# A change to a kernel

A Trainium2 kernel in Tile for eight cores. Each change is traced through the code before it is run; then its result is given, and at the end why.

## The inputs

From the reference program:

~~~python
kernel_name = 'mk_xattn_ffn_d1_seqx_r4_16de3d'
~~~

The reference program's inputs, by name, type and shape, before any split over the cores:

~~~text
x: bfloat16 [4, 512, 512]
ctx_2048: bfloat16 [4, 1024, 512]
mask_1xSxS2_ff0: bfloat16 [1, 512, 1024]
L0_xattn_Wq: bfloat16 [512, 2048]
L0_xattn_bq: bfloat16 [2048]
L0_xattn_Wk: bfloat16 [512, 512]
L0_xattn_bk: bfloat16 [512]
L0_xattn_Wv: bfloat16 [512, 512]
L0_xattn_bv: bfloat16 [512]
L0_xattn_Wo: bfloat16 [2048, 512]
L0_xattn_qn_w: bfloat16 [128]
L0_xattn_kn_w: bfloat16 [128]
L0_ffn_w_gate: bfloat16 [2048, 512]
L0_ffn_w_up: bfloat16 [2048, 512]
L0_ffn_w_down: bfloat16 [512, 2048]
~~~

## The kernel

This version passes the check below.

~~~python
import math
from contextlib import ExitStack
import concourse.bass as bass
import concourse.tile as tile
from concourse import mybir
from concourse.libnrt import (
    PhysicalAddress,
    get_dma_mask_from_physical,
    logical_to_physical_core_id,
)
from concourse.masks import make_identity
F32 = mybir.dt.float32
BF16 = mybir.dt.bfloat16
I32 = mybir.dt.int32
I16 = mybir.dt.int16
ALU = mybir.AluOpType
ACT = mybir.ActivationFunctionType
AX = mybir.AxisListType
ENG = mybir.EngineType
GROUPS = [list(range(8))]
MAGIC = 12582912.0
BMAGIC = 192.0
FFN_ELEMS = 2048 * 512
W_LIMIT = 4.0
M_LIMIT = 20.0
VW = 130
VOFF = 2048
KVW = VOFF + 16 * VW
PARTS = [(0, 256), (256, 384), (384, 512)]
def input_shard_spec():
    ab = ("core_a", "core_b")
    all8 = ("core_a", "core_b", "hbm")
    return {
        "x": (ab, "hbm", None),
        "ctx_2048": (ab, "hbm", None),
        "mask_1xSxS2_ff0": (None, "hbm", None),
        "L0_ffn_w_gate": (all8, None),
        "L0_ffn_w_up": (all8, None),
        "L0_ffn_w_down": (None, all8),
    }
def kernel(tc: tile.TileContext, ins: dict, outs: list) -> None:
    nc = tc.nc
    x, ctx, mask = ins["x"], ins["ctx_2048"], ins["mask_1xSxS2_ff0"]
    Wq, Wk, Wv, Wo = (ins["L0_xattn_" + n] for n in ("Wq", "Wk", "Wv", "Wo"))
    bq, bk, bv = (ins["L0_xattn_" + n] for n in ("bq", "bk", "bv"))
    qn, kn = ins["L0_xattn_qn_w"], ins["L0_xattn_kn_w"]
    wg, wu, wd = (ins["L0_ffn_" + n] for n in ("w_gate", "w_up", "w_down"))
    out = outs[0]
    with ExitStack() as es:
        cp = es.enter_context(tc.tile_pool(name="const", bufs=1))
        wp = es.enter_context(tc.tile_pool(name="work", bufs=2))
        ps = es.enter_context(tc.tile_pool(name="ps", bufs=1, space=bass.MemoryType.PSUM))
        def ps_s():
            return ps.tile([128, 2, 512], F32, name="s", tag="s", bufs=2)
        def ps_o(shape=(128, 512), dt=F32):
            return ps.tile(list(shape), dt, name="o", tag="o", bufs=3)
        def ps_t(shape=(128, 8, 128), dt=BF16):
            return ps.tile(list(shape), dt, name="t", tag="t", bufs=1)
        def w2k(name):
            return wp.tile([128, 4, 256], BF16, name=name, tag="pe", bufs=4)
        def pm2k(name):
            return wp.tile([128, 4, 256], BF16, name=name, tag="pm", bufs=3)
        def f4k(shape, name):
            return wp.tile(list(shape), F32, name=name, tag="f4", bufs=4)
        def t1k(shape, name):
            return wp.tile(list(shape), BF16, name=name, tag="t1", bufs=4)
        es.enter_context(tc.manual_schedule(engines={ENG.PE, ENG.Activation, ENG.DVE, ENG.SP}))
        wk_s = cp.tile([128, 4, 512], BF16, name="wk_s")
        wv_s = cp.tile([128, 4, 512], BF16, name="wv_s")
        x_n = cp.tile([128, 2, 512], BF16, name="x_n")
        wq_s = cp.tile([128, 4, 2048], BF16, name="wq_s", tag="b16")
        m_n = cp.tile([128, 2, 2, 512], BF16, name="m_n", tag="m4")
        w_n = [cp.tile([128, 1024], BF16, name=f"w_n{i}") for i in range(3)]
        vec_n = cp.tile([26, 128], BF16, name="vec_n")
        def row(v):
            return v[:].rearrange("(h d) -> h d", d=128)
        ctxT = cp.tile([128, 4, 512], BF16, name="ctxT", tag="cT")
        em = cp.tile([128, 8, 256], BF16, name="em", tag="c4")
        xl = cp.tile([128, 2, 512], BF16, name="xl")
        xT = cp.tile([128, 2, 4, 128], BF16, name="xT")
        wk_v = Wk[:, :].rearrange("(c p) n -> p c n", p=128)
        nc.scalar.dma_start(out=wk_s[:, 0, :], in_=wk_v[:, 0, :])
        nc.scalar.dma_start(out=wk_s[:, 1, :], in_=wk_v[:, 1, :])
        nc.scalar.dma_start(out=wk_s[:, 2:4, :], in_=wk_v[:, 2:4, :])
        nc.scalar.dma_start(out=vec_n[24:25, :], in_=row(qn))
        nc.gpsimd.dma_start(out=vec_n[0:16, :], in_=row(bq))
        nc.gpsimd.dma_start(out=vec_n[20:24, :], in_=row(bv))
        nc.gpsimd.dma_start(out=vec_n[16:20, :], in_=row(bk))
        nc.gpsimd.dma_start(out=vec_n[25:26, :], in_=row(kn))
        nc.scalar.preload_act_table_set("natural_log_exp_and_others")
        for lo, hi in ((0, 1), (1, 4)):
            nc.sync.dma_start_transpose(out=ctxT[:, lo:hi, :], in_=ctx[0, :, lo * 128:hi * 128])
        nc.sync.dma_start(out=x_n[:], in_=x[0, :, :].rearrange("(t p) n -> p t n", p=128))
        nc.sync.dma_start(out=wv_s[:], in_=Wv[:, :].rearrange("(c p) n -> p c n", p=128))
        wq_v = Wq[:, :].rearrange("(c p) n -> p c n", p=128)
        def load_wq(g):
            nc.sync.dma_start(out=wq_s[:, :, g * 512:(g + 1) * 512], in_=wq_v[:, :, g * 512:(g + 1) * 512])
        load_wq(0)
        half = nc.sync.partition_id() % 2
        for b, lo in enumerate((half * 512, (1 - half) * 512)):
            nc.sync.dma_start_transpose(out=em[:, b * 4:(b + 1) * 4, :], in_=mask[0, :, bass.ds(lo, 512)])
        ident = cp.tile([128, 128], BF16, name="ident")
        make_identity(nc, ident[:])
        onesm = cp.tile([128, 128], BF16, name="onesm")
        nc.vector.memset(onesm[:], 1.0 / 128.0)
        onesf = cp.tile([128, 128], F32, name="onesf")
        nc.vector.memset(onesf[:], 1.0)
        neghalf = cp.tile([128, 1], F32, name="neghalf")
        nc.vector.memset(neghalf[:], -0.5)
        eps6 = cp.tile([128, 1], F32, name="eps6")
        nc.vector.memset(eps6[:], 1e-6)
        eps5 = cp.tile([128, 1], F32, name="eps5")
        nc.vector.memset(eps5[:], 1e-5)
        magic = cp.tile([128, 1], F32, name="magic")
        nc.vector.memset(magic[:], MAGIC)
        lnsc = cp.tile([128, 1], F32, name="lnsc")
        nc.vector.memset(lnsc[:], -0.5 * math.log(128.0))
        kv = [cp.tile([128, KVW], BF16, name=f"kv{i}") for i in range(2)]
        def kT(j):
            return kv[j][:, 0:2048].rearrange("p (g e) -> p g e", g=4)
        def vv(j):
            return kv[j][:, VOFF:KVW].rearrange("p (t g c) -> p t g c", t=4, g=4)
        nc.gpsimd.memset(vv(0)[:, :, :, 128:130], 1.0)
        warm = ps_t((128, 128), F32)
        def warm_up(n):
            for _ in range(n):
                nc.tensor.matmul(warm[:], lhsT=onesm[:], rhs=onesm[:], start=True, stop=True)
        warm_up(22)
        st = cp.tile([128, 2, 6], F32, name="st")
        mv = cp.tile([128, 2, 2], F32, name="mv")
        rs = cp.tile([128, 2], F32, name="rs")
        wqk = cp.tile([128, 1], F32, name="wqk")
        vec = cp.tile([128, 26], F32, name="vec")
        def x_stats(t):
            nc.vector.bn_stats(out=st[:, t, :], in_=x_n[:, t, :])
            nc.vector.bn_aggr(out=mv[:, t, :], in_=st[:, t, :])
        def x_rstd():
            nc.scalar.activation(out=rs[:], in_=mv[:, :, 1], func=ACT.Ln, bias=eps5[:], scale=1.0)
            nc.scalar.activation(out=rs[:], in_=rs[:], func=ACT.Exp, scale=-0.5)
        ksq = cp.tile([128, 4, 512], BF16, name="ksq", tag="b6")
        kps = {}
        def k_proj(c):
            for g in (2, 3, 0, 1):
                if c == 0:
                    kps[g] = ps_s()[:, 0, :] if g < 2 else ps_o()[:]
                nc.tensor.matmul(kps[g], lhsT=wk_s[:, c, g * 128:(g + 1) * 128], rhs=ctxT[:, c, :], start=(c == 0), stop=(c == 3))
        def k_square(g):
            nc.scalar.activation(out=ksq[:, g, :], in_=kps[g], func=ACT.Square, bias=vec[:, 16 + g:17 + g], scale=1.0)
        def k_store(g):
            nc.vector.tensor_scalar(out=kT(0)[:, g, :], in0=kps[g], scalar1=vec[:, 16 + g:17 + g], scalar2=wqk[:], op0=ALU.add, op1=ALU.mult)
        kr = cp.tile([128, 16], BF16, name="kr")
        def k_ssq():
            ss = ps_o((128, 16), F32)
            for j in range(16):
                nc.tensor.matmul(ss[:, j:j + 1], lhsT=ksq[:, j // 4, (j % 4) * 128:(j % 4 + 1) * 128], rhs=onesm[:, 0:1], start=True, stop=True)
            kl = wp.tile([128, 16], F32, name="kl", bufs=1)
            nc.scalar.activation(out=kl[:], in_=ss[:], func=ACT.Ln, bias=eps6[:], scale=1.0)
            nc.scalar.activation(out=kr[:], in_=kl[:], func=ACT.Exp, bias=lnsc[:], scale=-0.5)
        def k_mul(gp):
            bc = ps_s()
            for j in range(8):
                nc.tensor.matmul(bc[:, j // 4, (j % 4) * 128:(j % 4 + 1) * 128], lhsT=kr[:, gp * 8 + j:gp * 8 + j + 1].broadcast_to([128, 128]), rhs=ident[:], start=True, stop=True)
            kk = kv[0][:, gp * 1024:(gp + 1) * 1024]
            nc.vector.tensor_mul(out=kk, in0=bc[:].rearrange("p a b -> p (a b)"), in1=kk)
        def v_proj(t):
            s = ps_o()
            for c in range(4):
                nc.tensor.matmul(s[:], lhsT=ctxT[:, c, t * 128:(t + 1) * 128], rhs=wv_s[:, c, :], start=(c == 0), stop=(c == 3))
            sv = s[:].rearrange("p (g d) -> p g d", g=4)
            nc.scalar.copy(out=vv(0)[:, t, :, 0:128], in_=sv)
        def xl_norm(t):
            nc.vector.tensor_scalar(out=xl[:, t, :], in0=x_n[:, t, :], scalar1=mv[:, t, 0:1], scalar2=rs[:, t:t + 1], op0=ALU.subtract, op1=ALU.mult)
        wst = cp.tile([128, 3], F32, name="wst")
        wb = [cp.tile([128, 1024], BF16, name=f"wb{i}") for i in range(3)]
        def w_sum(i):
            nc.vector.tensor_reduce(out=wst[:, i:i + 1], in_=w_n[i][:], axis=AX.X, op=ALU.add, apply_absolute_value=True)
        def exp_mask(b):
            emb = em[:, :, b * 128:(b + 1) * 128]
            nc.scalar.activation(out=emb, in_=emb, func=ACT.Exp)
        for c in range(4):
            k_proj(c)
            if c == 1:
                vt = ps_t((128, 26))
                nc.tensor.transpose(vt[:], vec_n[:], ident[0:26, 0:26])
                nc.vector.tensor_copy(out=vec[:], in_=vt[:])
                nc.vector.tensor_mul(out=wqk[:], in0=vec[:, 24:25], in1=vec[:, 25:26])
        x_stats(0)
        x_stats(1)
        k_square(2)
        x_rstd()
        k_square(3)
        v_proj(0)
        k_square(0)
        k_square(1)
        k_store(2)
        xl_norm(0)
        xl_norm(1)
        k_store(3)
        k_store(0)
        v_proj(1)
        nc.sync.dma_start_transpose(out=xT[:].rearrange("p t c q -> p (t c) q"), in_=xl[:].rearrange("p t n -> p (t n)"))
        load_wq(1)
        nc.sync.dma_start_transpose(out=w_n[0][:].rearrange("p (c f) -> p c f", c=4), in_=wg[:, :])
        nc.sync.dma_start_transpose(out=w_n[1][:].rearrange("p (c f) -> p c f", c=4), in_=wu[:, :])
        load_wq(2)
        nc.sync.dma_start_transpose(out=w_n[2][:].rearrange("p (j d) -> p j d", j=2), in_=wd[:, :])
        load_wq(3)
        k_store(1)
        v_proj(2)
        k_ssq()
        v_proj(3)
        k_mul(0)
        k_mul(1)
        exp_mask(0)
        exp_mask(1)
        QT = cp.tile([128, 16, 256], BF16, name="QT", tag="b8a")
        qb01 = cp.tile([128, 2, 4, 256], BF16, name="qb01")
        qr = cp.tile([128, 4, 8], BF16, name="qr")
        qbs, sqs, late = {}, {}, []
        def q_half(g, jp):
            if jp == 0:
                if g == 2:
                    late.append(cp.tile([128, 2, 4, 256], BF16, name="qb23", tag="cT"))
                qbs[g] = late[0][:, g - 2, :, :] if g >= 2 else qb01[:, g, :, :]
            qb = qbs[g]
            q = ps_o((128, 2, 256))
            for j in range(2):
                h = g * 4 + jp * 2 + j
                for c in range(4):
                    nc.tensor.matmul(q[:, j, :], lhsT=wq_s[:, c, h * 128:(h + 1) * 128], rhs=xT[:, :, c, :], start=(c == 0), stop=(c == 3))
            for j in range(2):
                h = g * 4 + jp * 2 + j
                if (g, jp) in ((1, 1), (3, 0)):
                    nc.vector.tensor_scalar_add(out=qb[:, jp * 2 + j, :], in0=q[:, j, :], scalar1=vec[:, h:h + 1])
                else:
                    nc.scalar.activation(out=qb[:, jp * 2 + j, :], in_=q[:, j, :], func=ACT.Identity, bias=vec[:, h:h + 1], scale=1.0)
        def q_square(g):
            sq = w2k("sq")
            eng = nc.gpsimd if g >= 2 else nc.vector
            eng.tensor_mul(out=sq[:], in0=qbs[g], in1=qbs[g])
            sqs[g] = sq
        def q_proj(g):
            q_half(g, 0)
            q_half(g, 1)
            q_square(g)
        def q_ssq(g):
            sq = sqs.pop(g)
            ss = ps_t((128, 8), F32)
            for j in range(8):
                nc.tensor.matmul(ss[:, j:j + 1], lhsT=sq[:, j // 2, (j % 2) * 128:(j % 2 + 1) * 128], rhs=onesm[:, 0:1], start=True, stop=True)
            ql = wp.tile([128, 8], F32, name="ql", tag="nl", bufs=3)
            nc.scalar.activation(out=ql[:], in_=ss[:], func=ACT.Ln, bias=eps6[:], scale=1.0)
            nc.scalar.activation(out=qr[:, g, :], in_=ql[:], func=ACT.Exp, scale=-0.5)
        def q_mul(g, t):
            bc = ps_t((128, 4, 128), F32)
            for j in range(4):
                nc.tensor.matmul(bc[:, j, :], lhsT=qr[:, g, j * 2 + t:j * 2 + t + 1].broadcast_to([128, 128]), rhs=ident[:], start=True, stop=True)
            q = slice(t * 128, (t + 1) * 128)
            nc.vector.tensor_mul(out=QT[:, g * 4:g * 4 + 4, q], in0=bc[:], in1=qbs[g][:, :, q])
        w_sum(0)
        q_proj(0)
        with tc.collective(replica_groups=GROUPS, shared_outs=[kv[1][:]], sems=1, alternate_barrier_sems=True) as cc:
            for arm in tc.SwitchCoreId([ENG.Pool], n=128):
                me = arm.pa.phys
                other = me ^ 1
                pa = PhysicalAddress.from_phys(other)
                cc.remote_dma(kv[1][:], kv[0][:], remote_sem=cc.sems[0], pid=pa.pnc, routing_id=pa.rid, dma_engine_mask=get_dma_mask_from_physical(me, other))
            cc.wait_inc(cc.sems[0], 16, acquire=[kv[1][:]])
        mx = cp.tile([128, 2, 512], BF16, name="mx", tag="s2")
        rmx = cp.tile([128, 3], F32, name="rmx")
        bad = cp.tile([128, 3], BF16, name="bad")
        cnt = cp.tile([128, 1], F32, name="cnt")
        flag = cp.tile([128, 1], I32, name="flag")
        def bound_check():
            yield
            for t in range(2):
                nc.vector.tensor_scalar(out=mx[:].rearrange("p t e -> p (t e)"), in0=m_n[:, t, :, :].rearrange("p b e -> p (b e)"), scalar1=1.0, scalar2=-3.0e38, op0=ALU.mult, op1=ALU.max, accum_out=rmx[:, t:t + 1])
                yield
            nc.vector.tensor_copy(out=rmx[:, 2:3], in_=wqk[:])
            yield
            nc.vector.tensor_mul(out=rmx[:], in0=rmx[:], in1=rmx[:])
            yield
            nc.vector.tensor_scalar(out=bad[:, 0:2], in0=rmx[:, 0:2], scalar1=M_LIMIT * M_LIMIT, scalar2=None, op0=ALU.is_gt)
            yield
            nc.vector.tensor_scalar(out=bad[:, 2:3], in0=rmx[:, 2:3], scalar1=W_LIMIT * W_LIMIT, scalar2=None, op0=ALU.is_gt)
            yield
            bt = ps_o((128, 3), F32)
            nc.tensor.matmul(bt[:], lhsT=onesm[:], rhs=bad[:], start=True, stop=True)
            yield
            nc.vector.tensor_reduce(out=cnt[:], in_=bt[:], axis=AX.X, op=ALU.max)
            yield
            nc.vector.tensor_scalar(out=flag[:], in0=cnt[:], scalar1=0.0, scalar2=None, op0=ALU.is_gt)
        chk = bound_check()
        def step(it):
            next(it, None)
        step(chk)
        q_half(1, 0)
        w_sum(1)
        q_half(1, 1)
        q_ssq(0)
        q_half(2, 0)
        q_mul(0, 0)
        q_square(1)
        q_half(2, 1)
        q_square(2)
        w_sum(2)
        wall = cp.tile([128, 8, 3], F32, name="wall")
        with tc.collective(replica_groups=GROUPS, shared_outs=[wall[:]], sems=1) as cc:
            inc = cc.remote_dma_broadcast_einops(wall[:], wst[:], remote_sem=cc.sems[0], repeat="R p f -> S p R f")
            cc.wait_inc(cc.sems[0], inc, acquire=[wall[:]])
        wsum = cp.tile([128, 3], F32, name="wsum")
        wmean = cp.tile([128, 3], F32, name="wmean")
        wscale = cp.tile([128, 3], F32, name="wscale")
        wsend = cp.tile([128, 2048], BF16, name="wsend", tag="b6")
        wsend_d = cp.tile([128, 1024], BF16, name="wsend_d")
        def w_total():
            nc.vector.tensor_reduce(out=wsum[:], in_=wall[:].rearrange("p r f -> p f r"), axis=AX.X, op=ALU.add)
        def w_means():
            wtp = ps_t((128, 3), F32)
            nc.tensor.matmul(wtp[:], lhsT=onesf[:], rhs=wsum[:], start=True, stop=True)
            nc.vector.tensor_scalar(out=wmean[:], in0=wtp[:], scalar1=1.0 / FFN_ELEMS, scalar2=1e-5, op0=ALU.mult, op1=ALU.max)
            nc.vector.reciprocal(out=wscale[:], in_=wmean[:])
        def w_round(i):
            nc.gpsimd.tensor_scalar(out=wb[i][:], in0=w_n[i][:], scalar1=wscale[:, i:i + 1], scalar2=BMAGIC, op0=ALU.mult, op1=ALU.add)
        def w_clip(i):
            nc.vector.tensor_scalar(out=wb[i][:], in0=wb[i][:], scalar1=BMAGIC + 1.0, scalar2=BMAGIC - 1.0, op0=ALU.min, op1=ALU.max)
        def w_store(i):
            dst = wsend[:, i * 1024:(i + 1) * 1024] if i < 2 else wsend_d[:]
            nc.gpsimd.tensor_scalar_sub(out=dst, in0=wb[i][:], scalar1=BMAGIC)
        OT = cp.tile([128, 32, 128], BF16, name="OT", tag="b8b")
        xqT = cp.tile([128, 2, 4, 128], BF16, name="xqT")
        x1s = [cp.tile([128, 512], F32, name=f"x1_{t}") for t in range(2)]
        agus = [cp.tile([128, 2], F32, name=f"agu_{t}") for t in range(2)]
        def scal(name):
            return wp.tile([128, 1], F32, name=name, tag=name, bufs=2)
        xos = {}
        def wo_part(t, lo, hi, first=0, last=16):
            if lo == first:
                xos[t] = ps_t((128, 512), F32)[:] if t == 0 else ps_s()[:, 0, :] if last == 8 else ps_o()[:]
            for h in range(lo, hi):
                nc.tensor.matmul(xos[t], lhsT=OT[:, h * 2 + t, :], rhs=wo_s[:, h, :], start=(h == first), stop=(h == last - 1), skip_group_check=True)
        xqs = {}
        def ln2(t, off, base):
            x1, agu = x1s[t], agus[t]
            nc.vector.tensor_add(out=x1[:], in0=xos.pop(t), in1=base)
            yield
            st2 = wp.tile([128, 6], F32, name="st2")
            mv2 = wp.tile([128, 2], F32, name="mv2")
            nc.vector.bn_stats(out=st2[:], in_=x1[:])
            yield
            nc.vector.bn_aggr(out=mv2[:], in_=st2[:])
            yield
            d = f4k((128, 512), "d")
            if off:
                nc.gpsimd.tensor_scalar(out=d[:], in0=x1[:], scalar1=mv2[:, 0:1], scalar2=None, op0=ALU.subtract)
            else:
                nc.vector.tensor_scalar_sub(out=d[:], in0=x1[:], scalar1=mv2[:, 0:1])
            v2, zr = scal("v2"), scal("zr")
            nc.vector.tensor_scalar(out=v2[:], in0=mv2[:, 1:2], scalar1=1.0 + 1e-6, scalar2=1e-11, op0=ALU.mult, op1=ALU.add)
            nc.gpsimd.tensor_tensor(out=zr[:], in0=v2[:], in1=neghalf[:], op=ALU.pow)
            yield
            am, qs = scal("am"), scal("qs")
            nc.vector.tensor_reduce(out=am[:], in_=d[:], axis=AX.X, op=ALU.max, apply_absolute_value=True)
            yield
            nc.vector.tensor_scalar(out=am[:], in0=am[:], scalar1=1e-5 * math.sqrt(1e-11), scalar2=1.0 / 127.0, op0=ALU.max, op1=ALU.mult)
            yield
            nc.vector.reciprocal(out=qs[:], in_=am[:])
            yield
            dq = f4k((128, 512), "dq")
            nc.vector.tensor_scalar(out=dq[:], in0=d[:], scalar1=qs[:], scalar2=MAGIC, op0=ALU.mult, op1=ALU.add)
            az = scal("az")
            nc.vector.tensor_mul(out=az[:], in0=am[:], in1=zr[:])
            yield
            xqs[t] = dq
            nc.vector.tensor_scalar_mul(out=agu[:], in0=wmean[:, 0:2], scalar1=az[:])
        xtp = {}
        def low_half(word):
            return word[:].bitcast(BF16).rearrange("p (f two) -> p f two", two=2)[:, :, 0]
        def xq_transpose(t):
            xq = low_half(xqs.pop(t))
            tp = ps_t((128, 4, 128))
            for c in range(4):
                nc.tensor.transpose(tp[:, c, :], xq[:, c * 128:(c + 1) * 128], ident[:])
            xtp[t] = tp
        def xq_store(t):
            tp = xtp.pop(t)
            nc.vector.tensor_scalar(out=xqT[:, t, :, :], in0=tp[:].bitcast(I16), scalar1=127.0, scalar2=-128.0, op0=ALU.min, op1=ALU.max)
        W = cp.tile([128, 8, 2048], BF16, name="W")
        WD = cp.tile([128, 8, 1024], BF16, name="WD")
        def w_gather(dst, src):
            with tc.collective(replica_groups=GROUPS, shared_outs=[dst[:]], sems=1) as cc:
                inc = cc.remote_dma_broadcast_einops(dst[:], src[:], remote_sem=cc.sems[0], repeat="R p f -> S p R f")
                cc.wait_inc(cc.sems[0], inc, acquire=[dst[:]])
        blocks = [(t, g, b) for t in range(2) for g in range(4) for b in range(4)]
        NB = len(blocks)
        sts, pes, pms, accs = {}, {}, {}, {}
        def scores(k):
            t, g, b = blocks[k]
            s = ps_s()
            for i in range(2):
                e = b * 2 + i
                nc.tensor.matmul(s[:, i, :], lhsT=kT(e // 4)[:, g, (e % 4) * 128:(e % 4 + 1) * 128], rhs=QT[:, g * 4:g * 4 + 4, t * 128:(t + 1) * 128], start=True, stop=True)
            pe = w2k("pe")
            nc.scalar.activation(out=pe[:].rearrange("p a b -> p (a b)"), in_=s[:].rearrange("p a b -> p (a b)"), func=ACT.Exp)
            pes[k] = pe
        def masked(k):
            t, g, b = blocks[k]
            pm = pm2k("pm")
            nc.vector.tensor_mul(
                out=pm[:].rearrange("p a b -> p (a b)").rearrange("p (i h q) -> p i h q", i=2, h=4),
                in0=pes.pop(k)[:].rearrange("p a b -> p (a b)").rearrange("p (i h q) -> p i h q", i=2, h=4),
                in1=em[:, 2 * b:2 * b + 2, t * 128:(t + 1) * 128].unsqueeze(2).broadcast_to([128, 2, 4, 128]))
            pms[k] = pm
        def values(k):
            t, g, b = blocks[k]
            if b == 0:
                accs[t, g] = [ps_o((128, 2, VW)) for _ in range(2)]
            pm = pms.pop(k)[:].rearrange("p a b -> p (a b)").rearrange("p (i h q) -> p i h q", i=2, h=4)
            for h in range(4):
                for i in range(2):
                    e = b * 2 + i
                    nc.tensor.matmul(accs[t, g][h // 2][:, h % 2, 0:129], lhsT=pm[:, i, h, :], rhs=vv(e // 4)[:, e % 4, g, 0:129], start=(b == 0 and h % 2 == 0 and i == 0), stop=(b == 3 and i == 1), skip_group_check=True)
        ons, otp = {}, {}
        def normalise(t, g, hp):
            if hp == 0:
                ons[t, g] = t1k((128, 4, 128), "on")
            o, on = accs[t, g][hp], ons[t, g]
            rc = wp.tile([128, 2, 1], F32, name="rc", bufs=4)
            nc.vector.reciprocal(out=rc[:], in_=o[:, :, 128:129])
            nc.vector.tensor_mul(out=on[:, 2 * hp:2 * hp + 2, :], in0=o[:, :, 0:128], in1=rc[:].broadcast_to([128, 2, 128]))
        def o_transpose(t, g, tp=None):
            on = ons.pop((t, g))
            tp = ps_t((128, 4, 128)) if tp is None else tp
            for h in range(4):
                nc.tensor.transpose(tp[:, h, :], on[:, h, :], ident[:])
            otp[t, g] = tp
        def o_flip(g):
            on = ons.pop((0, g))
            dst = OT[:].rearrange("p (h t) q -> p t h q", t=2)[:, 0, 4 * g:4 * g + 4, :]
            nc.sync.dma_start_transpose(out=dst, in_=on[:].rearrange("p h d -> p (h d)"))
        def o_bias(g):
            dst = OT[:].rearrange("p (h t) q -> p t h q", t=2)[:, 0, 4 * g:4 * g + 4, :]
            nc.gpsimd.tensor_scalar_add(out=dst, in0=dst, scalar1=vec[:, 20 + g:21 + g])
        def o_store(t, g):
            tp = otp.pop((t, g))
            if (t, g) in ((0, 3), (1, 0), (1, 1), (1, 2)):
                nc.scalar.activation(out=OT[:, g * 8 + t:g * 8 + 8:2, :], in_=tp[:], func=ACT.Identity, bias=vec[:, 20 + g:21 + g], scale=1.0)
            else:
                nc.vector.tensor_scalar_add(out=OT[:, g * 8 + t:g * 8 + 8:2, :], in0=tp[:], scalar1=vec[:, 20 + g:21 + g])
        fillers = {}
        def at(k, fn):
            fillers.setdefault(k, []).append(fn)
        early, first = {}, {}
        def pre(k, fn):
            early.setdefault(k, []).append(fn)
        def lead(k, fn):
            first.setdefault(k, []).append(fn)
        recv = cp.tile([128, 2, 8, 512], BF16, name="recv")
        at(18, lambda: nc.vector.memset(recv[:, 0, 0, 0:1], 0.0))
        for k, g in ((1, 2), (3, 3)):
            at(k, lambda g=g: q_ssq(g))
        for k, g, t in ((2, 2, 0), (5, 3, 0), (9, 0, 1), (10, 1, 1), (13, 2, 1), (17, 3, 1)):
            at(k, lambda g=g, t=t: q_mul(g, t))
        pre(6, lambda: w_total())
        at(7, lambda: w_means())
        for i in range(3):
            at(7, lambda i=i: w_round(i))
        for k, g in ((9, 0), (13, 1), (18, 2), (22, 3)):
            pre(k, lambda g=g: o_bias(g))
        for i, (kc, kst) in enumerate(((10, 10), (14, 14), (18, 18))):
            pre(kc, lambda i=i: w_clip(i))
            pre(kst, lambda i=i: w_store(i))
        at(17, lambda: w_gather(W, wsend))
        at(20, lambda: w_gather(WD, wsend_d))
        for k, t, g in ((25, 1, 0), (26, 1, 1), (29, 1, 2)):
            at(k, lambda k=k, t=t, g=g: o_transpose(t, g, ps_o((128, 4, 128), BF16) if k == 25 else None))
            lead(k + 1, lambda t=t, g=g: o_store(t, g))
        for g in range(4):
            at(4 * g + 4, lambda g=g: o_flip(g))
        for q in range(4):
            at(20 + q, lambda q=q: wo_part(0, q * 4, q * 4 + 4))
        for k in (21, 22, 22, 22, 23, 23):
            pre(k, lambda: step(chk))
        at(23, lambda: step(chk))
        for k in (24, 25):
            pre(k, lambda: step(chk))
        ln2_0 = ln2(0, True, x_n[:, 0, :])
        pre(24, lambda: step(ln2_0))
        for k in (25, 26, 26):
            pre(k, lambda: step(ln2_0))
        at(29, lambda: step(ln2_0))
        for k in (30, 30, 31, 31):
            pre(k, lambda: step(ln2_0))
        for q in range(2):
            at(30 + q, lambda q=q: wo_part(1, q * 4, q * 4 + 4, last=8))
        scores(0)
        q_ssq(1)
        q_half(3, 0)
        masked(0)
        scores(1)
        q_half(3, 1)
        q_square(3)
        wo_s = cp.tile([128, 16, 512], BF16, name="wo_s", tag="b16")
        wo_v = Wo[:, :].rearrange("(h p) n -> p h n", p=128)
        for q in range(2):
            nc.sync.dma_start(out=wo_s[:, q * 8:(q + 1) * 8, :], in_=wo_v[:, q * 8:(q + 1) * 8, :])
        m_v = mask[0, :, :].rearrange("(t p) e -> p t e", p=128)
        nc.sync.dma_start(out=m_n[:, :, 0, :], in_=m_v[:, :, bass.ds(half * 512, 512)])
        nc.sync.dma_start(out=m_n[:, :, 1, :], in_=m_v[:, :, bass.ds((1 - half) * 512, 512)])
        q_mul(1, 0)
        for k in range(NB):
            for fn in first.get(k, []):
                fn()
            if k + 2 < NB:
                scores(k + 2)
            if k + 1 < NB:
                masked(k + 1)
            for fn in early.get(k, []):
                fn()
            if k % 4 == 0 and k > 0:
                normalise(*blocks[k - 1][:2], 1)
            ahead = k in (12, 16, 24, 30, 31)
            for fn in fillers.get(k, []) if ahead else []:
                fn()
            values(k)
            if k % 4 == 3:
                normalise(*blocks[k][:2], 0)
            for fn in [] if ahead else fillers.get(k, []):
                fn()
        def exact_attention(t):
            for h in range(16):
                g = h // 4
                s = ps_s()
                for j in range(2):
                    nc.tensor.matmul(s[:, j, :], lhsT=QT[:, h, t * 128:(t + 1) * 128], rhs=kT(j)[:, g, :], start=True, stop=True)
                sm = f4k((128, 2, 512), "sm")
                nc.vector.tensor_add(out=sm[:], in0=s[:], in1=m_n[:, t, :, :])
                nmx, den, rden = scal("nmx"), scal("den"), scal("rden")
                nc.vector.tensor_reduce(out=nmx[:], in_=sm[:].rearrange("p a b -> p (a b)"), axis=AX.X, op=ALU.max)
                nc.vector.tensor_scalar_mul(out=nmx[:], in0=nmx[:], scalar1=-1.0)
                p = w2k("p")
                nc.scalar.activation(out=p[:].rearrange("p a b -> p (a b)"), in_=sm[:].rearrange("p a b -> p (a b)"), func=ACT.Exp, bias=nmx[:], scale=1.0, accum_out=den[:])
                tp = ps_t()
                pf = p[:].rearrange("p a b -> p (a b)")
                for e in range(8):
                    nc.tensor.transpose(tp[:, e, :], pf[:, e * 128:(e + 1) * 128], ident[:])
                pT = pm2k("pT")
                nc.vector.tensor_copy(out=pT[:].rearrange("p a b -> p (a b)"), in_=tp[:].rearrange("p a b -> p (a b)"))
                o = ps_o((128, 128))
                pTf = pT[:].rearrange("p a b -> p (a b)")
                for e in range(8):
                    nc.tensor.matmul(o[:], lhsT=pTf[:, e * 128:(e + 1) * 128], rhs=vv(e // 4)[:, e % 4, g, 0:128], start=(e == 0), stop=(e == 7))
                nc.vector.reciprocal(out=rden[:], in_=den[:])
                on = t1k((128, 128), "onx")
                nc.vector.tensor_scalar_mul(out=on[:], in0=o[:], scalar1=rden[:])
                ot = ps_t((128, 128))
                nc.tensor.transpose(ot[:], on[:], ident[:])
                nc.vector.tensor_scalar_add(out=OT[:, h * 2 + t, :], in0=ot[:], scalar1=vec[:, 20 + g:21 + g])
        nc.gpsimd.memset(recv[:].rearrange("p a b c -> p (a b c)").bitcast(F32), 0.0)
        cc = es.enter_context(tc.collective(replica_groups=GROUPS, shared_outs=[recv[:]], sems=2 + len(PARTS), alternate_barrier_sems=True))
        out_v = out[:, :, :].flatten_outer_dims().rearrange("(r t p) d -> p r t d", p=128, t=2)
        sends = []
        def send_all():
            for arm in tc.SwitchCoreId([ENG.Pool, ENG.SP], n=256):
                rank = arm.logical % 8
                base = arm.logical - rank
                tgt = logical_to_physical_core_id(base % 128, arm.node_id_4, trn_type="TRN2")
                pa = PhysicalAddress.from_phys(tgt)
                mask = get_dma_mask_from_physical(arm.pa.phys, tgt)
                if not rank:
                    cc.wait_entry_barrier(synchronizes=[])
                for sem, (t, lo, hi, yo, store) in zip(cc.sems, sends):
                    if rank:
                        cc.remote_dma(recv[:, t, rank, lo:hi], yo, remote_sem=sem, pid=pa.pnc, routing_id=pa.rid, dma_engine_mask=mask)
                    else:
                        nc.gpsimd.tensor_copy(out=recv[:, t, 0, lo:hi], in_=yo)
                        cc.wait_inc(sem, 80, acquire=[recv[:, t, :, lo:hi]])
                        if store is not None:
                            nc.sync.dma_start(out=out_v[:, :, t, store:hi], in_=recv[:, t, :, store:hi])
            sends.clear()
        hbs = [
            QT[:].rearrange("p h q -> p (h q)").bitcast(F32).rearrange("p (n f) -> p n f", n=4),
            OT[:].rearrange("p h q -> p (h q)").bitcast(F32).rearrange("p (n f) -> p n f", n=4),
        ]
        hsts = [cp.tile([128, 2, 4], F32, name=f"hst_{t}") for t in range(2)]
        hqs = [scal(f"hqs{t}") for t in range(2)]
        hdqs = [scal(f"hdq{t}") for t in range(2)]
        hTs, hTt = {}, {}
        gus, sgs, hss_ = {}, {}, {}
        def gate_up(t, n, apart=False, mid=None):
            if apart:
                sg_ps, up = ps_o()[:], ps_s()[:, 1, :]
            else:
                s = ps_s()
                sg_ps, up = s[:, 0, :], s[:, 1, :]
            for gu in range(2):
                if gu and mid:
                    mid()
                for c in range(4):
                    nc.tensor.matmul(up if gu else sg_ps, lhsT=xqT[:, t, c, :], rhs=W[:, 2 * n:2 * n + 2, gu * 1024 + c * 256: gu * 1024 + (c + 1) * 256], start=(c == 0), stop=(c == 3))
            sg = f4k((128, 512), "sg")
            nc.scalar.activation(out=sg[:], in_=sg_ps, func=ACT.Silu, scale=agus[t][:, 0:1])
            gus[t, n], sgs[t, n] = up, sg
        def h_mul(t, n):
            hb = hbs[t][:, n, :]
            nc.vector.scalar_tensor_tensor(out=hb, in0=gus.pop((t, n)), scalar=agus[t][:, 1:2], in1=sgs.pop((t, n))[:], op0=ALU.mult, op1=ALU.mult)
        def h_max(t, n):
            nc.vector.tensor_reduce(out=hsts[t][:, 1, n:n + 1], in_=hbs[t][:, n, :], axis=AX.X, op=ALU.max, apply_absolute_value=True)
        def h_sq(t, n):
            hs = t1k((128, 512), "hs")
            nc.scalar.activation(out=hs[:], in_=hbs[t][:, n, :], func=ACT.Square, accum_out=hsts[t][:, 0, n:n + 1])
        hMs = [scal(f"hM{t}") for t in range(2)]
        def h_scale(t, dequant=False, meanwhile=None):
            hM = hMs[t]
            hss, hv, hr = scal("hss"), scal("hv"), scal("hr")
            nc.vector.tensor_reduce(out=hM[:], in_=hsts[t][:, 1, :], axis=AX.X, op=ALU.max)
            if dequant:
                nc.vector.tensor_reduce(out=hss[:], in_=hsts[t][:, 0, :], axis=AX.X, op=ALU.add)
            nc.vector.tensor_scalar(out=hM[:], in0=hM[:], scalar1=1e-8, scalar2=1.0 / 127.0, op0=ALU.max, op1=ALU.mult)
            if meanwhile:
                meanwhile()
            if dequant:
                nc.vector.tensor_scalar(out=hv[:], in0=hss[:], scalar1=1.0 / 2048.0, scalar2=1e-6, op0=ALU.mult, op1=ALU.add)
            nc.vector.reciprocal(out=hqs[t][:], in_=hM[:])
            def rest():
                if not dequant:
                    nc.vector.tensor_reduce(out=hss[:], in_=hsts[t][:, 0, :], axis=AX.X, op=ALU.add)
                    nc.vector.tensor_scalar(out=hv[:], in0=hss[:], scalar1=1.0 / 2048.0, scalar2=1e-6, op0=ALU.mult, op1=ALU.add)
                nc.gpsimd.tensor_tensor(out=hr[:], in0=hv[:], in1=neghalf[:], op=ALU.pow)
                nc.vector.tensor_mul(out=hdqs[t][:], in0=hMs[t][:], in1=wmean[:, 2:3])
                return lambda: nc.vector.tensor_mul(out=hdqs[t][:], in0=hdqs[t][:], in1=hr[:])
            return rest
        has = {}
        def h_magic(t, n, act):
            ha = f4k((128, 512), "ha")
            if act:
                nc.scalar.activation(out=ha[:], in_=hbs[t][:, n, :], func=ACT.Identity, scale=hqs[t][:], bias=magic[:])
            else:
                nc.vector.tensor_scalar(out=ha[:], in0=hbs[t][:, n, :], scalar1=hqs[t][:], scalar2=MAGIC, op0=ALU.mult, op1=ALU.add)
            has[t, n] = ha
        tps = {}
        def h_transpose(t, n):
            hq = low_half(has.pop((t, n)))
            tp = ps_o((128, 4, 128), BF16)
            for c in range(4):
                nc.tensor.transpose(tp[:, c, :], hq[:, c * 128:(c + 1) * 128], ident[:])
            tps[t, n] = tp
        def h_clip(t, n):
            hTs[t, n] = hTt[t][:, n, :, :]
            nc.vector.tensor_scalar(out=hTs[t, n], in0=tps.pop((t, n))[:].bitcast(I16), scalar1=127.0, scalar2=-128.0, op0=ALU.min, op1=ALU.max)
        def down(t, n, y, lo, hi, start, stop):
            for c in range(4):
                kk = n * 4 + c
                R, jj = kk // 2, kk % 2
                nc.tensor.matmul(y, lhsT=hTs[t, n][:, c, :], rhs=WD[:, R, jj * 512 + lo: jj * 512 + hi], start=(start and c == 0), stop=(stop and c == 3), skip_group_check=True)
        hTt[0] = cp.tile([128, 4, 4, 128], BF16, name="hT0", tag="c4")[:]
        hTt[1] = m_n[:].rearrange("p t b e -> p (t b e)").rearrange("p (n c q) -> p n c q", n=4, c=4)
        yo0 = cp.tile([128, 512], BF16, name="yo0")
        yo1 = cp.tile([128, 512], BF16, name="yo1")
        def result(t, yo, y, lo, hi, store):
            nc.vector.scalar_tensor_tensor(out=yo[:, lo:hi], in0=y, scalar=hdqs[t][:], in1=x1s[t][:, lo:hi], op0=ALU.mult, op1=ALU.add)
            sends.append((t, lo, hi, yo[:, lo:hi], store))
        def finish(ln2_1, wo_rest=None):
            nc.scalar.preload_act_table_set("silu_and_others")
            cc.rebase()
            gate_up(0, 0)
            if wo_rest:
                wo_rest()
            h_mul(0, 0)
            gate_up(0, 1)
            for _ in range(4):
                step(ln2_1)
            gate_up(0, 2)
            h_sq(0, 0)
            h_mul(0, 1)
            for _ in range(4):
                step(ln2_1)
            h_mul(0, 2)
            step(ln2_1)
            gate_up(0, 3, mid=lambda: xq_transpose(1))
            xq_store(1)
            h_sq(0, 1)
            h_max(0, 0)
            gate_up(1, 0)
            h_sq(0, 2)
            h_max(0, 1)
            h_mul(0, 3)
            h_max(0, 2)
            h_max(0, 3)
            rest0 = h_scale(0)
            h_sq(0, 3)
            h_mul(1, 0)
            gate_up(1, 1)
            h_magic(0, 0, True)
            h_magic(0, 1, False)
            h_max(1, 0)
            h_mul(1, 1)
            gate_up(1, 2)
            h_transpose(0, 1)
            h_transpose(0, 0)
            h_magic(0, 2, True)
            h_magic(0, 3, False)
            fin0 = rest0()
            h_clip(0, 1)
            h_mul(1, 2)
            h_clip(0, 0)
            h_max(1, 1)
            h_max(1, 2)
            gate_up(1, 3, True)
            h_transpose(0, 3)
            h_transpose(0, 2)
            h_sq(1, 0)
            h_sq(1, 1)
            h_mul(1, 3)
            h_sq(1, 2)
            h_clip(0, 3)
            h_max(1, 3)
            h_clip(0, 2)
            h_sq(1, 3)
            fin1 = h_scale(1, True)()
            y0s = [ps_t((128, 512), F32)[:, 0:256], ps_s()[:, 0, 0:256]]
            half = [(0, 256), (256, 512)]
            def down0(p, n, start=False, stop=False):
                lo, hi = half[p]
                down(0, n, y0s[p], lo, hi, start, stop)
            for n in (0, 1):
                for p in range(2):
                    down0(p, n, start=n == 0)
            down0(0, 3)
            down0(0, 2, stop=True)
            down0(1, 3)
            h_magic(1, 0, False)
            h_magic(1, 1, True)
            fin0()
            h_transpose(1, 0)
            result(0, yo0, y0s[0], 0, 256, 0)
            h_clip(1, 0)
            down0(1, 2, stop=True)
            h_magic(1, 2, False)
            h_magic(1, 3, True)
            h_transpose(1, 1)
            h_clip(1, 1)
            ys = [ps_s()[:, 0, :], ps_t((128, 512), F32)[:], ps_o()[:]]
            parts = [(ys[p][:, 0:hi - lo], lo, hi) for p, (lo, hi) in enumerate(PARTS)]
            def down1(p, n):
                y, lo, hi = parts[p]
                down(1, n, y, lo, hi, n == 0, n == 3)
            for p in range(3):
                down1(p, 0)
            result(0, yo0, y0s[1], 256, 512, 256)
            h_transpose(1, 2)
            h_clip(1, 2)
            h_transpose(1, 3)
            h_clip(1, 3)
            fin1()
            for p, store in enumerate((0, None, 256)):
                for n in range(1, 4):
                    down1(p, n)
                result(1, yo1, *parts[p], store)
            send_all()
        xq_transpose(0)
        xq_store(0)
        normalise(1, 3, 1)
        nc.vector.tensor_add(out=x1s[1][:], in0=xos.pop(1), in1=x_n[:, 1, :])
        unsafe = nc.values_load(flag[0:1, 0:1], engines=[ENG.PE, ENG.Activation, ENG.DVE, ENG.Pool, ENG.SP], min_val=0, max_val=1)
        with tc.If(unsafe == 0, preferred_fallthrough_block=True) as fast:
            wo_part(1, 8, 12, first=8)
            o_transpose(1, 3)
            o_store(1, 3)
            finish(ln2(1, False, x1s[1][:]), lambda: wo_part(1, 12, 16, first=8))
        with fast.Else():
            for t in range(2):
                exact_attention(t)
            wo_part(0, 0, 16)
            for _ in ln2(0, False, x_n[:, 0, :]):
                pass
            xq_transpose(0)
            xq_store(0)
            wo_part(1, 0, 16)
            finish(ln2(1, False, x_n[:, 1, :]))
~~~

## The check

Each version is built for the chip and then run in the instruction-level simulator with its race detector on. The run must end, and the outputs must be finite and agree with the reference within bounds. A version can fail by a data race, a semaphore race, a deadlock, NaN or inf, wrong values, a read of memory that it has not written, or a refusal by the build. The simulator fills memory that was never written with NaN and refuses most reads of bytes that still belong to an earlier tile. Tile gives a tile its slot at its first write; tiles of one tag take their slots in the order in which the code first writes them, while other ready work may be reordered; a deadlock over slots is found when the kernel is built. The race detector takes semaphore waits and drains, with what follows from them, as order. Queue order serves between TensorE's matmuls and transposes, except in the row-tile case below; on another engine it does not order a compute instruction's write after an earlier compute instruction's read, whatever the distance. It also counts as data races, when nothing orders them, two engines on one PSUM bank and 32-partition quadrant, reads included; two matmuls from different row tiles of one tiling mode into one bank and quadrant; and two Pool instructions in which different Q7 cores both read or both write the same 16 partitions, the cores being counted from each operand's start partition. A wait on an engine's compute instruction covers its earlier compute instructions. Most reads of SBUF or PSUM bytes last written under another tensor's name are refused, padding included.

## Change 1, to the kernel above

~~~diff
--- before.py
+++ after.py
@@ -459,7 +459,7 @@
         at(18, lambda: nc.vector.memset(recv[:, 0, 0, 0:1], 0.0))
         for k, g in ((1, 2), (3, 3)):
             at(k, lambda g=g: q_ssq(g))
-        for k, g, t in ((2, 2, 0), (5, 3, 0), (9, 0, 1), (10, 1, 1), (13, 2, 1), (17, 3, 1)):
+        for k, g, t in ((2, 2, 0), (5, 3, 0), (6, 0, 1), (9, 1, 1), (13, 2, 1), (17, 3, 1)):
             at(k, lambda g=g, t=t: q_mul(g, t))
         pre(6, lambda: w_total())
         at(7, lambda: w_means())
~~~

### Trace

1. One hunk, one line. The filler table of `q_mul` changes two keys: `(9, 0, 1)` becomes `(6, 0, 1)` and `(10, 1, 1)` becomes `(9, 1, 1)`. So `q_mul(0,1)` runs at k=6 instead of 9, and `q_mul(1,1)` at 9 instead of 10. Touched: PSUM tag "t" (bufs=1), `qr[:, 0:2, :]`, `qb01`, `QT[:, 0:8, 128:256]`, and the PE and DVE queues. No shape, semaphore count or pool size changes.

2. Which calls stand at each key? The lambdas bind g and t as defaults, so no late binding occurs. After the change the tag "t" users run: k=1 `q_ssq(2)`, k=2 `q_mul(2,0)`, k=3 `q_ssq(3)`, k=5 `q_mul(3,0)`, k=6 `q_mul(0,1)`, k=7 `w_means`, k=9 `q_mul(1,1)`, k=13 `q_mul(2,1)`, k=17 `q_mul(3,1)`, k=20 `wo_part(0, ...)`. All six pairs (g,t) remain, each once. `ahead` holds for 12, 16, 24, 30 and 31 only, so at 6 and 9 the fillers follow `values(k)`.

3. Are the inputs of `q_mul(0,1)` written by k=6? It reads `qr[:, 0, j*2+1]` and `qbs[0][:, :, 128:256]`. `qr[:, 0, :]` is written by `q_ssq(0)`, issued before the collective for `wall`. `qbs[0]` is `qb01[:, 0]`, filled by `q_proj(0)`. `qb01` has its own tag with bufs=1 and no other tile takes it. Both are under the names read, so the bytes exist.

4. Are the inputs of `q_mul(1,1)` written by k=9? `q_ssq(1)` stands just after `scores(0)`, before the loop, and `q_half(1, 0)` and `q_half(1, 1)` fill `qb01[:, 1]` earlier still. `ident` is constant. Closed.

5. Does the earlier write to `QT` meet a reader? Blocks k=0..15 have t=0, and `scores(k)` reads `QT[:, g*4:g*4+4, 0:128]`. The moved writes land in columns 128:256. The first t=1 reader is `scores(16)`, issued in trip 14, which reads heads 0..3, written at trip 6. `scores(20)`, issued in trip 18, reads heads 4..7, written at trip 9. Producers precede readers in program order, and Tile supplies the waits. Nothing older in columns 128:256 is needed, as `QT` carries no other data until `hbs` is used after the loop.

6. Can the single "t" slot deadlock? At k=6 the tile `bc` waits for `q_mul(3,0)`'s tile, last read by its DVE multiply in trip 5, which precedes everything of trip 6 on DVE. The DVE multiply of `q_mul(0,1)` follows `masked(7)` and `w_total` (a `pre` at 6). `w_total` waits for `wall`, sent from `wst`, whose three `w_sum` calls precede the loop. The send needs nothing from PE after trip 6. If `wall` is late, PE holds at `wtp` in trip 7, which needs `wsum` anyway.

7. Next, trip 7: `wtp` takes the slot after the k=6 multiply, is read by `wmean` on DVE and is freed. At k=9 `bc` follows that read. At k=13 `q_mul(2,1)` follows k=9's multiply. Allocation order and engine order agree, so no cycle forms.

8. PSUM banks: `bc` is [128,4,128] F32, 4*128*4 = 2048 bytes, one bank. Its four matmuls use full 128-row operands with disjoint columns, each start/stop alone, so clearing the bank's bits loses no sum. The Trainium skill's PSUM page states that engines must be kept apart per bank and quadrant; DVE's read comes after the four matmuls, and slot release orders the next writer.

9. Does DVE's two-input multiply matter? One input is PSUM (`bc`) and one SBUF (`qbs`), within the rule of one PSUM tensor input. The operands are the same as before, only placed elsewhere. Pool's `w_round` at 7 and `o_bias(0)` at 9 touch `wb` and `OT`, disjoint from `QT` and `qb01`.

10. The riskiest new access is the k=6 slot claim ahead of `w_means`; it closes through `q_mul(3,0)`'s DVE multiply in trip 5 and the in-order DVE work of trip 6. No fault was found, so the forecast is a pass with unchanged values.

Verdict before the run: it passes the check (chance of passing: 95 in 100).

### Result

The version passed the check.

## Why change 1 passed

A near version deadlocked:

~~~text
concourse.bass_interp.DeadlockException: Deadlock detected!
Tile t_1087 (needed by I-1088, InstMatmult from kernel.py::257) is waiting for a slot of tag 't' (without tag= or offset=, a tile's tag is its name) of pool 'ps' (bufs=1); all of that tag's slots are held by t_1066.
If the tiles on a line above must be live at the same time, raise bufs= for their tag or give some of them another tag.
Core 0, ins I-1089, InstMatmult from kernel.py::257 deadlocked waiting for instruction I-1088, InstMatmult from kernel.py::257 to start in instruction I-1089
[cut]
~~~

From that version to this one:

~~~diff
--- before.py
+++ after.py
@@ -460,5 +460,5 @@
         for k, g in ((1, 2), (3, 3)):
             at(k, lambda g=g: q_ssq(g))
-        for k, g, t in ((2, 2, 0), (5, 3, 0), (9, 0, 1), (13, 1, 1), (17, 2, 1), (21, 3, 1)):
+        for k, g, t in ((2, 2, 0), (5, 3, 0), (6, 0, 1), (9, 1, 1), (13, 2, 1), (17, 3, 1)):
             at(k, lambda g=g, t=t: q_mul(g, t))
         pre(6, lambda: w_total())
~~~

Tag "t" has one slot (`bufs=1`), and one user holds it for several trips. `wo_part(0, 0, 4)` at k=20 takes it through `ps_t((128, 512), F32)`. The accumulation runs over trips 20 to 23, and the tile is freed only after `nc.vector.tensor_add(out=x1[:], in0=xos.pop(t), in1=base)`, queued by `pre(24, ...)`. A `q_mul` that claims the slot before k=20 or after that read keeps clear of the hold.

In this version `(6, 0, 1), (9, 1, 1), (13, 2, 1), (17, 3, 1)` puts the last claim at 17. Each claim waits only for a DVE or ACT read of an earlier trip. The data are also in time: `scores(16)` and `scores(20)` are issued in trips 14 and 18, after the writes at 6 and 9.

The near version has `(21, 3, 1)`. There `q_mul(3, 1)` is registered before that trip's `wo_part`, so on PE its first matmul stands ahead of `wo_part`'s last twelve, which must run before the slot is freed. The message fits: counted from the diff's line numbers, kernel.py::257 is the matmul of `q_mul`, so t_1087 is a `bc` tile. It waits for tag 't', held by t_1066. Only the claim at k=21 falls inside a hold, and the tile of that tag written just before it is `wo_part`'s from k=20. I-1089, the next matmul of `q_mul`, waits for I-1088. The rule comes from the message (one slot, all held) and the code's order.

On a chip. No chip run of this version is shown, and a pass in the simulator leaves that open.

The trace in hindsight. The forecast was right. Steps 5 to 7 decided it: the two moved multiplies precede their readers, and each slot claim waits only on earlier work. The list of tag "t" users in step 2 is incomplete: `o_transpose` also claims the slot at k=26 and k=29, both after the release at k=24. Step 7 stops its slot walk at k=13, and step 10 calls the k=6 claim the riskiest. The tightest place is the four-trip hold from k=20, which step 2 lists but no step follows to its release at k=24; the claim at 17 keeps clear of it. The late `wall` of step 6 would be a delay and not a cycle; the pass does not show whether it arose.

To carry over. When calls that claim a single-slot PSUM tag are moved between trips, find the tile that holds the slot across trips and check that no claim falls between its first write and its last read, on the same engine queue.
